# A change to a kernel

A Trainium2 kernel in Tile. Each change is traced through the code before it is run; then its result is given, and at the end why.

## The inputs

From the reference program:

~~~python
kernel_name = 'mk_gnn_preln_d1_gnn_r8_e6f850'
def setup_inputs(seed: int=0):
    np.random.seed(seed)
    _w = jnp.asarray
    def _rec_inputs():
        import jax
        import jax.numpy as jnp
        _gk = jax.random.key(seed)
        x = -0.000202 + 1 * jax.random.normal(jax.random.fold_in(_gk, 1), (12500, 128), jnp.float32)
        _s = jax.random.randint(jax.random.fold_in(_gk, 2), (200000,), 0, 12500, jnp.int32)
        _d = jax.random.randint(jax.random.fold_in(_gk, 3), (200000,), 0, 12500, jnp.int32)
        _loop = jnp.arange(12500, dtype=jnp.int32)
        src = jnp.concatenate([_s, _d, _loop])
        dst = jnp.concatenate([_d, _s, _loop])
        _o = jnp.argsort(dst, stable=True)
        src = src[_o]
        dst = dst[_o]
        edge_attr_20 = -8.62073e-06 + 0.999901 * jax.random.normal(jax.random.fold_in(_gk, 12), (412500, 20), jnp.float32)
        edge_weight = jax.random.uniform(jax.random.fold_in(_gk, 13), (412500,), jnp.float32, 0.0, 0.999999)
        return (x, src, dst, edge_attr_20, edge_weight)
    x, src, dst, edge_attr_20, edge_weight = _rec_inputs()
    def _L0_gnn_setup():
        import jax, jax.numpy as jnp
        import numpy as np
        N_ATOMS = 6250
        N_EDGES = 200000
        N_ATOM_BASIS = 128
        N_RBF = 20
        N_FILTERS = 128
        LOG2 = 0.6931471805599453
        def ssp(x):
            return jax.nn.softplus(x) - LOG2
        key = jax.random.key(seed)
        ks = jax.random.split(key, 16)
        x = jax.random.normal(ks[0], (N_ATOMS, N_ATOM_BASIS), dtype=jnp.float32)
        f_ij = jax.random.normal(ks[1], (N_EDGES, N_RBF), dtype=jnp.float32)
        rcut_ij = jax.random.uniform(ks[2], (N_EDGES,), dtype=jnp.float32)
        idx_i = jnp.sort(jax.random.randint(ks[3], (N_EDGES,), 0, N_ATOMS))
        idx_j = jax.random.randint(ks[4], (N_EDGES,), 0, N_ATOMS)
        s = lambda fi: 1.0 / np.sqrt(fi)
        W_in2f = jax.random.normal(ks[5], (N_ATOM_BASIS, N_FILTERS), dtype=jnp.float32) * s(N_ATOM_BASIS)
        W_f1 = jax.random.normal(ks[6], (N_RBF, N_FILTERS), dtype=jnp.float32) * s(N_RBF)
        b_f1 = jnp.zeros((N_FILTERS,), dtype=jnp.float32)
        W_f2 = jax.random.normal(ks[7], (N_FILTERS, N_FILTERS), dtype=jnp.float32) * s(N_FILTERS)
        b_f2 = jnp.zeros((N_FILTERS,), dtype=jnp.float32)
        W_o1 = jax.random.normal(ks[8], (N_FILTERS, N_ATOM_BASIS), dtype=jnp.float32) * s(N_FILTERS)
        b_o1 = jnp.zeros((N_ATOM_BASIS,), dtype=jnp.float32)
        W_o2 = jax.random.normal(ks[9], (N_ATOM_BASIS, N_ATOM_BASIS), dtype=jnp.float32) * s(N_ATOM_BASIS)
        b_o2 = jnp.zeros((N_ATOM_BASIS,), dtype=jnp.float32)
        return {'x': x, 'f_ij': f_ij, 'rcut_ij': rcut_ij, 'idx_i': idx_i, 'idx_j': idx_j, 'W_in2f': W_in2f, 'W_f1': W_f1, 'b_f1': b_f1, 'W_f2': W_f2, 'b_f2': b_f2, 'W_o1': W_o1, 'b_o1': b_o1, 'W_o2': W_o2, 'b_o2': b_o2}
    _L0_gnn_all = _L0_gnn_setup()
    _L0_gnn_in = {k: v for k, v in _L0_gnn_all.items() if k in ('W_in2f', 'W_f1', 'b_f1', 'W_f2', 'b_f2', 'W_o1', 'b_o1', 'W_o2', 'b_o2')}
    del _L0_gnn_all
    return {'x': x, 'src': src, 'dst': dst, 'edge_attr_20': edge_attr_20, 'edge_weight': edge_weight, 'L0_gnn_W_in2f': _L0_gnn_in['W_in2f'], 'L0_gnn_W_f1': _L0_gnn_in['W_f1'], 'L0_gnn_b_f1': _L0_gnn_in['b_f1'], 'L0_gnn_W_f2': _L0_gnn_in['W_f2'], 'L0_gnn_b_f2': _L0_gnn_in['b_f2'], 'L0_gnn_W_o1': _L0_gnn_in['W_o1'], 'L0_gnn_b_o1': _L0_gnn_in['b_o1'], 'L0_gnn_W_o2': _L0_gnn_in['W_o2'], 'L0_gnn_b_o2': _L0_gnn_in['b_o2']}
~~~

## The kernel

This version passes the check below. Parts that the changes do not touch are left out, as marked.

~~~python
from contextlib import ExitStack
import concourse.bass as bass
import concourse.tile as tile
from concourse import mybir
from concourse.ap import dram_disjoint_views
from concourse.masks import make_identity
from concourse._compat import with_exitstack
F32 = mybir.dt.float32
BF16 = mybir.dt.bfloat16
F16 = mybir.dt.float16
I32 = mybir.dt.int32
AF = mybir.ActivationFunctionType
ALU = mybir.AluOpType
PSUM = bass.MemoryType.PSUM
P = 128
TG = 16
CH = 512
NCHUNK = TG * P // CH
QT = CH // P
# ... lines 20 to 25 left out
WR = 32
UT = 6
BIG = float(1 << 11)
# ... lines 29 to 54 left out
):
    nc = tc.nc
    N, D = x.shape
    NG, _, RBF, _ = f_t.shape
    NT = NG * TG
# ... lines 60 to 62 left out
    parts = next(n for n in range(3, SUMT + 1) if SUMT % n == 0)
    const = ctx.enter_context(tc.tile_pool(name="const", bufs=1))
# ... lines 65 to 67 left out
    assert sum(SEGS) == NG
    NCH = ceil_div(n_edges, CH)
    class Segment:
        def __init__(self, k):
            self.g0 = sum(SEGS[:k])
            self.c0 = self.g0 * NCHUNK
            self.c1 = min((self.g0 + SEGS[k]) * NCHUNK, NCH)
            own = [c * CH * N // n_edges for c in (self.c0, self.c1)]
# ... lines 76 to 83 left out
            self.rows = self.row(NBLK)
            self.table = tc.dram_tile([self.rows, RW], F32, name=f"slots{k}")
            self.views = dram_disjoint_views(self.table[:, :], VIEWS + 1)
            self.clears = []
            self.cleared = self.c0 + (self.c1 - self.c0) // 2 if k == 0 else self.c0
# ... lines 89 to 92 left out
    def sbuf(name, shape, dtype=F32):
        return const.tile(shape, dtype, name=name)
    def spread(t, n):
        return t[:, None, :].to_broadcast([t.shape[0], n, P])
    QN = QT * P
    NQ = ceil_div(N, QN)
    NC = NG * NCHUNK
    NPART = ceil_div(NC, P)
    WP = 3 * WR
    tables = [(0, QN)]
    for q in range(NQ):
        start = max(0, q * QN - NEAR)
        tables.append((start, (q + 1) * QN + NEAR + P - start))
    table_of = []
    for c in range(NC):
        n = c * CH * N // n_edges
        table_of.append(0 if n < QN - NEAR - P else min(n // QN, NQ - 1) + 1)
    ident = sbuf("ident", [P, P])
    eps = sbuf("eps", [P, 1])
    half = sbuf("half", [P, 1])
    win, wf1, wf2, wo1, wo2 = (sbuf(n, [P, P]) for n in ("win", "wf1", "wf2", "wo1", "wo2"))
    bf1, nbf1, bo1 = (sbuf(n, [P, 1]) for n in ("bf1", "nbf1", "bo1"))
    bf2, bo2 = (sbuf(n, [P, P]) for n in ("bf2", "bo2"))
    before = sbuf("before", [P, P])
    spare = sbuf("spare", [P, 1])
    prow = sbuf("prow", [WP, 1])
    ones = sbuf("ones", [P, 1])
# ... lines 120 to 130 stand in the diff
    h3 = tc.dram_tile([NTILE * P, 3 * P], BF16, name="h3")
    h3_t = [tc.dram_tile([r, 3 * P], BF16, name=f"h3_{i}") for i, (_, r) in enumerate(tables)]
    rel_d = tc.dram_tile([NC, CH], BF16, name="rel_d")
    sums = tc.dram_tile([SUMT * P, P], F32, name="sums")
    segs = [Segment(k) for k in range(len(SEGS))]
    ln = ctx.enter_context(tc.tile_pool(name="ln", bufs=2))
    state = ctx.enter_context(tc.tile_pool(name="state", bufs=1))
    early_room = state.tile([P, NTILE * P], F32, name="early_room", tag="agg")
    parts_c = [(c0, min(P, NC - c0)) for c0 in range(0, NC, P)]
# ... lines 140 to 143 left out
    heads = [slice(0, FIRST), slice(FIRST, NC)]
    shifts = [sbuf(f"shift{i}", [1, h.stop - h.start], I32) for i, h in enumerate(heads)]
# ... lines 146 to 148 left out
    base, last_w, strays, kept_in = (early_row(k) for k in range(1, 5))
    def load_x(q):
        n = min(QT, NTILE - q * QT)
        full = min(n, N // P - q * QT)
        xb = ln.tile([P, QT, P], F32, name="xb")
        if full < n:
            nc.vector.memset(xb[:, full:n, :], 0.0)
            nc.sync.dma_start(xb[:N % P, full, :], x[q * QN + full * P:N, :])
        if full:
            nc.sync.dma_start(xb[:, :full, :], x[q * QN:q * QN + full * P, :]
                              .rearrange("(c p) f -> p c f", p=P))
        return xb
# ... lines 161 to 175 stand in the diff
        nc.vector.tensor_scalar(kept_in[:, h], strays[:, h], 0.0, None, op0=ALU.max)
        nc.vector.tensor_tensor(kept_in[:, h], kept_in[:, h], last_w[:, h], op=ALU.min)
        nc.vector.tensor_copy(shifts[i], kept_in[:, h])
        nc.vector.tensor_tensor(strays[:, h], strays[:, h], kept_in[:, h], op=ALU.not_equal)
        nc.vector.tensor_reduce(bad[:, NFLAG - 1 - i:NFLAG - i], strays[:, h],
                                axis=mybir.AxisListType.X, op=ALU.max)
    def part_load(k):
        c0, n = parts_c[k]
        nc.sync.dma_start(dc[k][:n, :], dst_c[c0:c0 + n, :])
    def relative(k):
        n = parts_c[k][1]
        d0 = ln.tile([P, 1], F32, name="d0")
        nc.vector.tensor_copy(d0[:n, :], dc[k][:n, 0:1])
        nc.vector.tensor_scalar(rel[:n, k, :], dc[k][:n, :], d0[:n, :], None, op0=ALU.subtract)
    def rel_store(k):
        c0, n = parts_c[k]
        nc.sync.dma_start(rel_d[c0:c0 + n, :], rel[:n, k, :])
    def ranges(psum):
        ends = ln.tile([P, 2, NPART], F32, name="ends", bufs=1)
        for i, op in enumerate((ALU.max, ALU.min)):
            for k in range(NPART):
                nc.vector.tensor_reduce(ends[:, i, k:k + 1], rel[:, k, :],
                                        axis=mybir.AxisListType.X, op=op)
# ... lines 199 to 204 stand in the diff
        nc.tensor.matmul(nbad, worst, ones, start=True, stop=True)
        nc.vector.tensor_copy(bad[:, NFLAG - 3:NFLAG - 2], nbad)
    def constants():
        early[0] = load_x(0)
        part_load(0)
        first_load(0)
        nc.sync.dma_start(win, w_in2f)
        for j in range(NCHUNK):
            nc.sync.dma_start(wf1[32 * j:32 * j + RBF, :], w_f1)
        nc.scalar.preload_act_table_set("natural_log_exp_and_others")
        nc.scalar.dma_start(bf1, b_f1[:, None])
# ... lines 216 to 222 stand in the diff
                       allow_small_or_imprecise_dtypes=True)
        nc.gpsimd.memset(after, 1.0)
        nc.gpsimd.affine_select(out=after, in_=after, compare_op=ALU.is_ge, fill=0.0, base=-1,
                                pattern=[[1, P]], channel_multiplier=-1)
        nc.gpsimd.memset(zero, 0.0)
        nc.gpsimd.memset(before, 1.0)
        nc.gpsimd.affine_select(out=before, in_=before, compare_op=ALU.is_ge, fill=0.0, base=-1,
# ... lines 230 to 243 stand in the diff
        nc.vector.tensor_copy(prow, prow_i)
        nc.vector.scalar_tensor_tensor(after, ident, BIG, after, op0=ALU.mult, op1=ALU.add)
# ... lines 246 to 268 stand in the diff
        if xb is None:
            xb = load_x(q)
            for _ in range(3):
                yield
        st = ln.tile([P, QT, 6], F32, name="st")
        mv = ln.tile([P, QT, 2], F32, name="mv")
# ... lines 275 to 277 left out
        rs = ln.tile([P, QT], F32, name="rs")
        nc.scalar.activation(rs[:, :n], mv[:, :n, 1], AF.Ln, bias=eps)
        nc.scalar.activation(rs[:, :n], rs[:, :n], AF.Exp, scale=-0.5)
        yield
        ve = ln.tile([P, QT], F32, name="ve")
        nc.vector.tensor_scalar(ve[:, :n], mv[:, :n, 1], EPS, -0.5, op0=ALU.add, op1=ALU.mult)
        r2 = ln.tile([P, QT], F32, name="r2")
# ... lines 285 to 291 left out
        yield
        xps = psum.tile([P, QT, P], F32, name="xps", tag="acc")
        for i in range(n):
            nc.tensor.transpose(xps[:, i, :], xb[:, i, :], ident)
        xT = ln.tile([P, QT, P], F32, name="xT")
        nc.scalar.activation(xT[:, :n, :], xps[:, :n, :], AF.Relu)
        yield
        hps = psum.tile([P, QT, P], F32, name="hps", tag="acc")
        for i in range(n):
            nc.tensor.matmul(hps[:, i, :], xT[:, i, :], win, start=True, stop=True)
        hb = ln.tile([P, QT, 3, P], BF16, name="hb")
        nc.scalar.activation(hb[:, :n, 0, :], hps[:, :n, :], AF.Copy)
        yield
        left = ln.tile([P, QT, P], F32, name="left")
        nc.vector.tensor_sub(left[:, :n, :], hps[:, :n, :], hb[:, :n, 0, :])
        nc.scalar.activation(hb[:, :n, 1, :], left[:, :n, :], AF.Copy)
        yield
        nc.vector.tensor_sub(hb[:, :n, 2, :], left[:, :n, :], hb[:, :n, 1, :])
        for (b, rows), table in zip(tables, h3_t):
            lo = max(0, b - q * QN) // P
            hi = min(n, (b + rows - q * QN) // P)
            if lo < hi:
# ... lines 314 to 317 left out
                if b + rows == QN:
                    yield
            if q == NQ - 1:
                for r in range(NTILE * P - b, rows, P):
# ... lines 322 to 326 left out
        yield
    def softplus_parts(a, r, z, bias):
        nc.scalar.activation(a, z, AF.Abs, bias=bias)
        nc.scalar.activation(r, z, AF.Relu, bias=bias)
# ... lines 331 to 333 left out
    def softplus_logs(a):
        nc.scalar.activation(a, a, AF.Exp, scale=-1.0)
        nc.scalar.activation(a, a, AF.Ln, bias=half, scale=0.5)
    def finish(t0, n, sT, quad, psum):
        n0 = t0 * P
        full = min(n, N // P - t0)
        rest = N - n0 - full * P if full < n else 0
        xo = quad.tile([P, QT, P], F32, name="xo", bufs=6)
        pieces = []
        if full:
            pieces.append((P, slice(0, full), slice(n0, n0 + full * P)))
        if rest:
            pieces.append((rest, slice(full, n), slice(n0 + full * P, N)))
        for p, cs, rows in pieces:
            nc.sync.dma_start(xo[:p, cs, :], x[rows, :].rearrange("(c p) f -> p c f", p=p))
        yield
        z = psum.tile([P, 2, CH], F32, name="z_out", tag="z")[:, 0, :n * P]
        nc.tensor.matmul(z, wo1, sT, start=True, stop=True)
        a_n = quad.tile([P, 2, CH], F32, name="a_out", tag="a", bufs=2)[:, 0, :n * P]
        r_n = quad.tile([P, 2, CH], F32, name="r_out", tag="r", bufs=3)[:, 0, :n * P]
        softplus_parts(a_n, r_n, z, bo1)
        softplus_logs(a_n)
        yield
        nc.vector.tensor_add(r_n, r_n, a_n)
        for p, cs, rows in pieces:
            xi = xo[:p, cs, :]
            nc.vector.tensor_add(xi, xi, spread(bo2[:p, :], xi.shape[1]))
        yield
        v = psum.tile([P, QT, P], F32, name="v_out", tag="v", bufs=3)
        for i in range(n):
            nc.tensor.matmul(v[:, i, :], r_n[:, i * P:(i + 1) * P], wo2, start=True, stop=True)
        yield
        for p, cs, rows in pieces:
            xi = xo[:p, cs, :]
            nc.vector.tensor_add(xi, xi, v[:p, cs, :])
        yield
        for p, cs, rows in pieces:
            nc.sync.dma_start(out[rows, :].rearrange("(c p) f -> p c f", p=p), xo[:p, cs, :])
    def anyway(edge, quad, psum):
        none = edge.tile([P, SUMT // parts * P], F32, name="none", bufs=1)
        nc.vector.memset(none, 0.0)
        rows = sums[:, :].rearrange("(p a c) f -> a p (c f)", p=P, a=parts)
        for a in range(parts):
            nc.sync.dma_start(rows[a], none)
        with tc.For_i(0, NG, 1) as g:
            f = edge.tile([P, CH], F32, name="f")
            for j in range(NCHUNK):
# ... lines 381 to 383 left out
            for name, t in (("src", src_t), ("dst", dst_t)):
                e = edge.tile([P, TG], I32, name=name)
                nc.sync.dma_start(e, t[:, bass.ds(g * TG, TG)])
                ends.append(e)
# ... lines 388 to 391 left out
            a = edge.tile([P, NCHUNK, CH], F32, name="a")
            r = edge.tile([P, NCHUNK, CH], F32, name="r")
            for c in range(NCHUNK):
                z = psum.tile([P, 2, CH], F32, name="z")[:, 0, :]
# ... lines 396 to 402 left out
            for t in range(TG):
                c, i = divmod(t, QT)
                nodes = psum.tile([P, P], F32, name="nodes")
                nc.tensor.transpose(nodes, src[:, t:t + 1].to_broadcast([P, P]), ident)
                same = quad.tile([P, P], F32, name="same")
# ... lines 408 to 413 left out
                one = slice(t, t + 1)
# ... lines 415 to 423 left out
                v = psum.tile([P, P], F32, name="v", bufs=3)
# ... lines 425 to 431 left out
                acc = psum.tile([P, P], F32, name="acc")
# ... lines 433 to 438 left out
        for t0 in range(0, NTILE, QT):
# ... lines 440 to 442 left out
            tps = psum.tile([P, QT, P], F32, name="t_out", tag="nodes")
# ... lines 444 to 447 left out
            for _ in finish(t0, n, sT[:, :n, :].rearrange("p c f -> p (c f)"), quad, psum):
                pass
    with tc.tile_pool(name="edge", bufs=2) as edge, tc.tile_pool(
        name="quad", bufs=3
    ) as quad, tc.tile_pool(name="psum", bufs=1, space=PSUM) as psum, tc.tile_pool(name="state_ps", bufs=1, space=PSUM) as state_ps:
        NB = 2
        SB = 8
# ... lines 455 to 459 left out
        def clear(seg):
            todo = []
            def put(b, e, low):
# ... lines 463 to 465 left out
                for q in range(0, 2 * (e - b), P):
                    n = min(P, 2 * (e - b) - q)
                    for r in range(low, half - low, ZN * ZR):
                        w = min(ZN * ZR, half - low - r)
                        todo.append((
                            v[q:q + n, r * RW:(r + w) * RW].rearrange("r (k f) -> r k f", f=ZR * RW),
                            zero[:n, None, :].to_broadcast([n, w // ZR, ZR * RW])))
# ... lines 473 to 476 left out
            for b in range(full, NBLK):
# ... lines 478 to 480 left out
                for r in range(2):
                    r0 = seg.row(b) + r * half + low
                    todo.append((seg.views[VIEWS][r0:r0 + n * ZR, :]
                                 .rearrange("(q c) f -> q (c f)", c=ZR), zero[:n, :]))
            return todo
        class Group:
            def __init__(self, g):
                self.g = g
                self.seg = next(s for s in segs if s.g0 * NCHUNK <= g * NCHUNK < s.c1)
                self.n = min(NCHUNK, NCH - g * NCHUNK)
                if g % NB == 0:
                    f = edge.tile([P, NB, CH], F32, name="f")
                    for j in range(NCHUNK):
# ... lines 494 to 498 left out
                if i % SB == 0:
                    w = min(SB, ceil_div(self.seg.c1, NCHUNK) - g) * TG
                    cols = slice(g * TG, g * TG + w)
# ... lines 502 to 507 left out
                self.at = slice(i % SB * TG, (i % SB + 1) * TG)
                if g == 0:
                    rel_store(0)
                self.rel = edge.tile([WP, NCHUNK, CH], BF16, name="rel", bufs=4)
                nc.sync.dma_start(self.rel, rel_d[g * NCHUNK:(g + 1) * NCHUNK, :][None, :, :]
                                  .to_broadcast([WP, NCHUNK, CH]))
# ... lines 514 to 516 left out
            def rows(self, c):
                k = self.g * NCHUNK + c
                t = table_of[k]
                i = int(k >= FIRST)
                at = k - heads[i].start
                self.near[c] = edge.tile([WP, P], BF16, name="near", bufs=8)
                start = nc.sync.value_load(shifts[i][0:1, at:at + 1], min_val=0,
                                           max_val=tables[t][1] - WR)
                nc.sync.dma_start(self.near[c], h3_t[t][bass.ds(start, WR), :]
                                  .rearrange("r (k f) -> (r k) f", f=P))
            def columns(self):
                if len(self.cols) == 3:
                    w, src_i, _ = self.cols
                    part = edge.tile([P, SB * TG], I32, name="part")
                    nc.vector.tensor_scalar(part[:, :w], src_i[:, :w], 7, None,
                                            op0=ALU.logical_shift_right)
                    blk = edge.tile([P, SB * TG], F32, name="blk")
                    nc.vector.tensor_copy(blk[:, :w], part[:, :w])
                    nc.vector.tensor_scalar(src_i[:, :w], src_i[:, :w], P - 1, None,
                                            op0=ALU.bitwise_and)
                    place = edge.tile([P, SB * TG], F32, name="place")
                    nc.vector.tensor_copy(place[:, :w], src_i[:, :w])
                    seg = self.seg
                    row = edge.tile([P, 2, SB * TG], F32, name="row_of")
                    for i in range(2):
                        r = row[:, i, :w]
                        nc.vector.tensor_scalar(r, blk[:, :w], float(i - seg.b0), 0.0,
                                                op0=ALU.add, op1=ALU.max)
                        nc.vector.tensor_scalar(r, r, float(seg.b1 - seg.b0), float(P),
                                                op0=ALU.min, op1=ALU.mult)
                        nc.vector.scalar_tensor_tensor(r, blk[:, :w], float(seg.T * P), r,
                                                       op0=ALU.mult, op1=ALU.add)
                    row_t = row[:, :, :w].rearrange("p i (c t) -> p i c t", t=QT)
                    start = edge.tile([P, SB * TG], F32, name="start")
                    start_t = start[:, :w].rearrange("p (c t) -> p c t", t=QT)
                    nc.vector.tensor_copy(start_t[:, :, 0], row_t[:, 0, :, 0])
                    nc.vector.tensor_add(start_t[:, :, 1:3], row_t[:, 0, :, 1:3],
                                         row_t[:, 1, :, 1:3])
                    for t, half in ((1, -1.0), (2, 0.0)):
                        nc.vector.tensor_scalar(start_t[:, :, t], start_t[:, :, t], 0.5,
                                                seg.T * P / 2 + half, op0=ALU.mult, op1=ALU.add)
                    nc.vector.tensor_scalar(start_t[:, :, 3], row_t[:, 1, :, 3],
                                            seg.T * P - 1.0, None, op0=ALU.add)
                    self.cols += [blk, place, start]
                self.rcut, self.blk, self.place, self.start = (t[:, self.at] for t in self.cols[2:])
            def hidden(self, c):
                z = psum.tile([P, 2, CH], F32, name="z")
                for k in range(2):
                    rows = slice(32 * (c + k), 32 * (c + k) + RBF)
                    nc.tensor.matmul(z[:, k, :], wf1[rows, :], self.f[rows, :],
                                     start=True, stop=True)
                a = quad.tile([P, 2, CH], F32, name="a", bufs=2)
                nc.scalar.activation(a, z, AF.Abs, bias=bf1)
                nc.scalar.activation(a, a, AF.Exp, scale=-1.0)
                self.pair[c] = z, a
            def hidden_log(self, c):
                _, a = self.pair[c]
                nc.scalar.activation(a, a, AF.Ln, bias=half, scale=0.5)
            def hidden_end(self, c):
                z, a = self.pair[c]
                r = quad.tile([P, 2, CH], F32, name="r")
                nc.vector.scalar_tensor_tensor(r, z, nbf1, a, op0=ALU.max, op1=ALU.add)
                self.pair[c] = r
            def blocks(self, c):
                inb = quad.tile([P, QT, NBLK], F16, name="inb")
                nc.vector.tensor_tensor(
                    inb, count_ps[:, None, :NBLK].to_broadcast([P, QT, NBLK]),
                    self.blk[:, c * QT:(c + 1) * QT, None].to_broadcast([P, QT, NBLK]),
                    op=ALU.is_equal)
                self.inb[c] = inb.rearrange("p t b -> p (t b)")
            def rank(self, c):
                seg = self.seg
                if c == 0:
                    self.top = edge.tile([P, TG], F32, name="top")
                    self.slot = edge.tile([P, TG], I32, name="slot", bufs=4)
                k = self.g * NCHUNK + c
                if k > seg.c0:
                    self.pass_on()
                if k == seg.cleared and k > seg.c0:
                    used = self.used()
                    self.limit(6 * len(segs), ALU.is_gt, seg.low, used[:, :, :NBLK - 1])
                    self.limit(6 * len(segs) + 1, ALU.is_gt, seg.low_last, used[:, :, NBLK - 1:])
                nc.tensor.matmul(free, after, self.inb[c], start=k == seg.c0, stop=False,
                                 skip_group_check=True)
                kept["inb"] = self.inb[c]
            def rank_end(self, c):
                nc.vector.tensor_reduce(self.top[:, c * QT:(c + 1) * QT], free_v,
                                        axis=mybir.AxisListType.X, op=ALU.max)
                seg = self.seg
                if self.g * NCHUNK + c == seg.c1 - 1:
                    self.pass_on()
                    i = 6 * segs.index(seg)
                    used = self.used()
                    self.limit(i, ALU.is_lt, seg.low, used[:, :, :NBLK - 1])
                    self.limit(i + 1, ALU.is_lt, seg.low_last, used[:, :, NBLK - 1:])
                    both = used.rearrange("p (r t) b -> p r t b", t=2)
                    nc.vector.tensor_add(both[:, :, 0, :], both[:, :, 0, :], both[:, :, 1, :])
                    for b0, b1 in ((0, seg.b0), (seg.b0, seg.b1), (seg.b1, NBLK)):
                        i += 1
# ... lines 616 to 629 stand in the diff
                                 skip_group_check=True)
            def used(self):
                used = state.tile([1, QT, NBLK], F32, name="used")
                nc.vector.tensor_copy(used.rearrange("p t b -> p (t b)"), free[0:1, :])
                return used
            def limit(self, k, op, bound, used):
# ... lines 636 to 638 left out
                nc.vector.tensor_scalar(bad[:, k:k + 1], ext, float(bound), None, op0=op)
            def window(self, c):
                at = quad.tile([WP, CH], BF16, name="at")
                nc.vector.tensor_tensor(at, prow_ps.to_broadcast([WP, CH]), self.rel[:, c, :],
                                        op=ALU.is_equal)
                self.at_w = at
# ... lines 645 to 653 stand in the diff
            def value(self, c, v):
                r = self.pair[c // 2 * 2][:, c % 2, :]
                for i in range(QT):
                    nc.tensor.matmul(v[:, i, :], r[:, i * P:(i + 1) * P], wf2,
                                     start=False, stop=True, skip_group_check=True)
                return v
            def pick(self, c, at, ps):
                near = self.near.pop(c)
                for i in range(QT):
                    nc.tensor.matmul(ps[:, i, :], at[:, i * P:(i + 1) * P], near,
                                     start=i == 0, stop=i == QT - 1, skip_group_check=True)
            def picked(self, c, ps):
                hg = quad.tile([P, QT, P], F32, name="hg", bufs=2)
# ... lines 667 to 671 left out
            def message(self, c, v, hg):
                if c % 2 == 0:
                    kept["o"] = quad.tile([P, 2 * QT, RW], F32, name="o", bufs=4)
# ... lines 675 to 679 left out
                for i in range(QT):
                    j = c * QT + i
                    put = nc.gpsimd.indirect_dma_start(
                        out=views[j % VIEWS],
                        out_offset=bass.IndirectOffsetOnAxis(ap=self.slot[:, j:j + 1], axis=0),
# ... lines 685 to 687 left out
                    if i == 0 and self.g * NCHUNK + c == self.seg.cleared:
# ... lines 689 to 694 left out
        class Collect:
            def __init__(self, seg):
                self.seg = seg
                self.units = []
                b = 0
                while b < NBLK:
                    T = seg.tiles(b)
                    n = next(n for n in (4, 2, 1) if n == 1 or n * T <= UT and b % n == 0
# ... lines 703 to 705 left out
                    self.units += [(b, n, t0, t1 - t0) for t0, t1 in zip(cuts, cuts[1:])]
                    b += n
                self.m, self.to, self.acc, self.done, self.kept = {}, {}, {}, [], []
            def load(self, u):
                if u >= len(self.units):
                    return
                b, nb, t0, nt = self.units[u]
                T, r = self.seg.tiles(b), self.seg.row(b)
                m = edge.tile([P, UT, RW], F32, name="m", bufs=5)
# ... lines 715 to 720 left out
            def compare(self, u):
                _, nb, _, nt = self.units[u]
                n = nb * nt
                to = edge.tile([P, UT, P], F32, name="to", bufs=3)
                nc.vector.tensor_tensor(to[:, :n, :], count_ps[:, None, :].to_broadcast([P, n, P]),
                                        self.m[u][:, :n, P:].to_broadcast([P, n, P]),
                                        op=ALU.is_equal)
                self.to[u] = to
            def add(self, u):
                b0, nb, t0, nt = self.units[u]
                m, to = self.m.pop(u), self.to.pop(u)
                for j in range(nb * nt):
                    b, t = b0 + j // nt, t0 + j % nt
                    i = b % QT
                    if i == 0 and t == 0:
                        self.acc[b // QT] = psum.tile([P, QT, P], F32, name="acc")
                    nc.tensor.matmul(self.acc[b // QT][:, i, :], m[:, j, :P], to[:, j, :],
                                     start=t == 0, stop=t == self.seg.tiles(b) - 1)
                    if t == self.seg.tiles(b) - 1 and (i == QT - 1 or b == NBLK - 1):
                        self.done.append(b)
                        owed.append(self)
            def ends(self, u):
                b0, nb, t0, nt = self.units[u]
                b = b0 + nb - 1
                return t0 + nt == self.seg.tiles(b) and (b % QT == QT - 1 or b == NBLK - 1)
            def keep(self):
                for b in self.done:
# ... lines 748 to 750 left out
                        kept["agg"] = state.tile([P, NBLK, P], F32, name="agg")
                    sums_b = kept["agg"][:, b0:b + 1, :]
                    if self.seg is segs[0]:
                        nc.scalar.activation(sums_b, acc[:, :b + 1 - b0, :], AF.Copy)
                    else:
                        nc.vector.tensor_add(sums_b, sums_b, acc[:, :b + 1 - b0, :])
# ... lines 757 to 793 stand in the diff
            for c in owed:
                c.keep()
            owed.clear()
            if has(k + 1):
                g, c = of(k + 1)
                vs[k + 1] = g.value(c, bs.pop(k + 1))
                ps = psum.tile([P, QT, P], F32, name="picked", tag="v", bufs=3)
                g.pick(c, ats.pop(k + 1), ps)
            if has(k + 2):
                bs[k + 2] = of(k + 2)[0].bias(of(k + 2)[1])
            if has(k + 1):
# ... lines 805 to 830 stand in the diff
        AHEAD = 3
        clears = [(seg, d) for seg in segs for d in clear(seg)]
        due = [seg.cleared - 20 if seg is segs[0] else seg.c0 - 10 for seg in segs]
        todo = [sum(seg is s for s, _ in clears) for seg in segs]
        t0, i = 0, 0
        while i < len(segs):
            j = max(range(i, len(segs)), key=lambda j: sum(todo[i:j + 1]) / (due[j] - t0))
            n = sum(todo[i:j + 1])
            for m in range(n):
                zeros.setdefault(t0 + m * (due[j] - t0) // n, []).append(clears.pop(0))
            t0, i = due[j], j + 1
        at = [seg.c1 + 9 for seg in segs[:-1]]
        work = [sum(seg.tiles(b) for b in range(NBLK)) for seg in segs[:-1]]
        end = NCH + 6
        rate = {}
        while len(rate) < len(at):
            n = len(at) - len(rate)
            j = max(range(n), key=lambda j: sum(work[j:n]) / (end - at[j]))
            for i in range(j, n):
                rate[i] = sum(work[j:n]) / (end - at[j])
            end = at[j]
        pos = 0.0
        todo = []
        for i, c in enumerate(collects[:-1]):
            for u, (_, nb, _, nt) in enumerate(c.units):
                pos = max(pos, at[i])
                todo.append((int(pos), c, u))
                pos += nb * nt / rate[i]
        i, k = 0, todo[0][0]
        units[k] = [todo[0][1:]]
        while i < len(todo):
            k += 1
            while i < len(todo) and todo[i][0] < k:
                if i + 1 < len(todo):
                    units.setdefault(k, []).append(todo[i + 1][1:])
                else:
                    units.setdefault(k, [])
                i += 1
                if todo[i - 1][1].ends(todo[i - 1][2]):
                    break
        def rest():
# ... lines 872 to 879 stand in the diff
                if k + 1 < NPART:
                    part_load(k + 1)
                yield
                yield
                rel_store(k)
                for _ in range(4):
# ... lines 886 to 901 stand in the diff
            constants()
            nc.scalar.activation(count_ps, places, AF.Copy)
# ... lines 904 to 917 stand in the diff
                for c, u in now:
                    if u == 0:
# ... lines 920 to 933 stand in the diff
            worst = state.tile([1, 1], F32, name="worst")
            nc.vector.tensor_reduce(worst, bad, axis=mybir.AxisListType.X, op=ALU.max)
            nc.vector.tensor_copy(flag, worst)
            last = collects[-1]
            outs = []
            for b in range(0, NBLK, QT):
                n = min(QT, NBLK - b)
                sT = kept["agg"][:, b:b + n, :].rearrange("p c f -> p (c f)")
                outs.append(finish(b, n, sT, quad, psum))
            def go(q):
                if 0 <= q < NQ:
                    next(outs[q], None)
# ... lines 946 to 950 left out
            for u in range(len(last.units)):
                last.load(u + AHEAD)
                if u + 1 < len(last.units):
# ... lines 954 to 973 left out
    with tc.If(missed > 0):
        with tc.tile_pool(name="any_e", bufs=2) as edge, tc.tile_pool(
            name="any_q", bufs=2
        ) as quad, tc.tile_pool(name="any_ps", bufs=1, space=PSUM) as psum:
            anyway(edge, quad, psum)
_WEIGHTS = ["W_in2f", "W_f1", "b_f1", "W_f2", "b_f2", "W_o1", "b_o1", "W_o2", "b_o2"]
def kernel(**inputs):
    import numpy as np
    import concourse.bacc as bacc
    from concourse.bass_utils import run_bass_kernel_spmd
# ... lines 984 to 988 left out
    def padded(a, spread=0):
        more = np.arange(pad, dtype=a.dtype) * spread % x.shape[0]
# ... lines 991 to 995 left out
    f_t = f_t.reshape(-1, NCHUNK, CH, n_rbf).transpose(0, 1, 3, 2)
# ... lines 997 to 1007 left out
    args = [
        nc.dram_tensor(f"in_{k}", a.shape, mybir.dt.from_np(a.dtype), kind="ExternalInput").ap()
        for k, a in arrays.items()
    ]
    args.append(nc.dram_tensor("out_0", x.shape, F32, kind="ExternalOutput").ap())
# ... lines 1013 to 1016 left out
~~~

## The check

Each version is built for the chip and then run in the instruction-level simulator with its race detector on. The run must end, and the outputs must be finite and agree with the reference within bounds. A version can fail by a data race, a semaphore race, a deadlock, NaN or inf, wrong values, a read of memory that it has not written, or a refusal by the build. The simulator fills memory that was never written with NaN and refuses most reads of bytes that still belong to an earlier tile. Tile gives a tile its slot at its first write; tiles of one tag take their slots in the order in which the code first writes them, while other ready work may be reordered; a deadlock over slots is found when the kernel is built. The race detector takes semaphore waits and drains, with what follows from them, as order. Queue order serves between TensorE's matmuls and transposes, except in the row-tile case below; on another engine it does not order a compute instruction's write after an earlier compute instruction's read, whatever the distance. It also counts as data races, when nothing orders them, two engines on one PSUM bank and 32-partition quadrant, reads included; two matmuls from different row tiles of one tiling mode into one bank and quadrant; and two Pool instructions in which different Q7 cores both read or both write the same 16 partitions, the cores being counted from each operand's start partition. A wait on an engine's compute instruction covers its earlier compute instructions. Most reads of SBUF or PSUM bytes last written under another tensor's name are refused, padding included.

## Change 1, to the kernel above

~~~diff
--- before.py
+++ after.py
@@ -120,11 +120,9 @@
     flag = sbuf("flag", [1, 1], I32)
     after = sbuf("after", [P, P], F16)
     rest_of = sbuf("rest_of", [P, P], F16)
-    ones_b = sbuf("ones_b", [P, P], BF16)
     turn = sbuf("turn", [P, NCHUNK, QT])
     places = sbuf("places", [P, P])
     bf12 = sbuf("bf12", [P, P])
-    bf2_p = sbuf("bf2_p", [3, P], BF16)
     zero = sbuf("zero", [P, ZR * RW])
     bad = sbuf("bad", [1, NFLAG])
     none = sbuf("none", [P, 3 * P], BF16)
@@ -161,15 +159,16 @@
     def first_load(i):
         h = heads[i]
         nc.sync.dma_start(first[:, h], dst_c[h, 0:1].rearrange("c o -> o c"))
-    def bounds(i):
+    def bounds(i, engine):
         h = heads[i]
         c0 = h.start
         while c0 < h.stop:
             t = table_of[c0]
             c1 = next((c for c in range(c0, h.stop) if table_of[c] != t), h.stop)
-            nc.gpsimd.memset(base[:, c0:c1], float(tables[t][0]))
-            nc.gpsimd.memset(last_w[:, c0:c1], float(tables[t][1] - WR))
+            engine.memset(base[:, c0:c1], float(tables[t][0]))
+            engine.memset(last_w[:, c0:c1], float(tables[t][1] - WR))
             c0 = c1
+            yield
     def shift(i):
         h = heads[i]
         nc.vector.tensor_sub(strays[:, h], first[:, h], base[:, h])
@@ -199,6 +198,8 @@
                 yield
         nc.vector.tensor_scalar(ends[:, 0, :], ends[:, 0, :], float(WR), None, op0=ALU.is_ge)
         nc.vector.tensor_scalar(ends[:, 1, :], ends[:, 1, :], 0.0, None, op0=ALU.is_lt)
+        while quads:
+            yield
         worst = ln.tile([P, 1], F32, name="worst_rel", bufs=1)
         nc.vector.tensor_reduce(worst, ends, axis=mybir.AxisListType.XY, op=ALU.max)
         nbad = psum.tile([P, QT, P], F32, name="nbad", tag="acc")[:1, 0, :1]
@@ -216,7 +217,8 @@
         nc.scalar.dma_start(wf2, w_f2)
         nc.scalar.dma_start(bf2, b_f2[None, :].to_broadcast([P, P]))
         make_identity(nc, ident)
-        bounds(0)
+        for _ in bounds(0, nc.gpsimd):
+            pass
         prow_i = early_room[:WP, rows_at + 5 * NC:rows_at + 5 * NC + 1].bitcast(I32)
         nc.gpsimd.iota(prow_i, pattern=[[0, 1]], base=0, channel_multiplier=43)
         nc.gpsimd.iota(places, pattern=[[1, P]], base=0, channel_multiplier=0,
@@ -230,14 +232,12 @@
                                 pattern=[[-1, P]], channel_multiplier=1)
         nc.gpsimd.iota(spare, pattern=[[1, 1]], base=N, channel_multiplier=1,
                        allow_small_or_imprecise_dtypes=True)
-        bounds(1)
         nc.vector.memset(eps, EPS)
         nc.vector.memset(half, 0.5)
         nc.vector.memset(bad, 0.0)
         nc.vector.memset(rel[:, NPART - 1, :], 0.0)
         nc.vector.memset(ones, 1.0)
         nc.vector.memset(none, 0.0)
-        nc.vector.memset(ones_b, 1.0)
         for t in range(QT):
             nc.vector.memset(turn[:, :, t:t + 1], -1.0 if t % 2 else 1.0)
         nc.vector.tensor_scalar(prow_i, prow_i, 7, None, op0=ALU.logical_shift_right)
@@ -246,23 +246,16 @@
         nc.vector.tensor_scalar(rest_of, after, -1.0, 1.0, op0=ALU.mult, op1=ALU.add)
     def biases(psum):
         nc.vector.tensor_scalar(nbf1, bf1, -1.0, None, op0=ALU.mult)
-        left = ln.tile([1, P], F32, name="bf2_left", bufs=1)
         b12 = psum.tile([P, QT, P], F32, name="b12", tag="acc")[:, 0, :]
         nc.tensor.matmul(b12, bf1.to_broadcast([P, P]), wf2, start=True, stop=True)
         nc.vector.tensor_add(bf12, b12, bf2)
-        nc.vector.tensor_copy(left, bf12[0:1, :])
-        for k in range(3):
-            part = ln.tile([1, P], BF16, name="bf2_part", bufs=3)
-            nc.vector.tensor_copy(part, left)
-            if k < 2:
-                nc.vector.tensor_sub(left, left, part)
-            nc.sync.dma_start(bf2_p[k:k + 1, :], part)
     def late_loads():
         nc.sync.dma_start(wo1, w_o1)
         nc.sync.dma_start(wo2, w_o2)
         nc.sync.dma_start(bo1, b_o1[:, None])
         nc.sync.dma_start(bo2, b_o2[None, :].to_broadcast([P, P]))
     early = {}
+    quads = []
     def make_h(q, psum):
         n = min(QT, NTILE - q * QT)
         xb = early.pop(q, None)
@@ -616,14 +609,14 @@
                         if b0 < b1:
                             self.limit(i + 1, ALU.is_gt, seg.tiles(b0) * P // 2,
                                        both[:, :, 0, b0:b1])
-                if c == self.n - 1:
-                    w = self.n * QT
-                    top = self.top[:, :w]
+                if c == self.n - 1 or self.g == 0:
+                    w = slice(c * QT if self.g == 0 else 0, (c + 1) * QT)
+                    top = self.top[:, w]
                     nc.vector.scalar_tensor_tensor(top, top, -BIG,
-                                                   turn.rearrange("p c t -> p (c t)")[:, :w],
+                                                   turn.rearrange("p c t -> p (c t)")[:, w],
                                                    op0=ALU.add, op1=ALU.mult)
-                    nc.vector.tensor_add(top, top, self.start[:, :w])
-                    nc.vector.tensor_scalar(self.slot[:, :w], top, 0.0, float(seg.rows - 1),
+                    nc.vector.tensor_add(top, top, self.start[:, w])
+                    nc.vector.tensor_scalar(self.slot[:, w], top, 0.0, float(seg.rows - 1),
                                             op0=ALU.max, op1=ALU.min)
             def pass_on(self):
                 nc.tensor.matmul(free, rest_of, kept["inb"], start=False, stop=False,
@@ -645,9 +638,9 @@
             def bias(self, c):
                 v = psum.tile([P, QT, P], F32, name="v", bufs=3)
                 if self.g * NCHUNK + c < 2:
-                    nc.tensor.matmul(v.rearrange("p t f -> p (t f)"), ones_b[:3, :],
-                                     spread(bf2_p, QT), start=True, stop=False,
-                                     skip_group_check=True)
+                    nc.tensor.matmul(v.rearrange("p t f -> p (t f)"),
+                                     ones[0:1, :].to_broadcast([1, P]), spread(bf12[0:1, :], QT),
+                                     start=True, stop=False, skip_group_check=True)
                 else:
                     nc.scalar.activation(v, spread(bf12, QT), AF.Copy)
                 return v
@@ -757,37 +750,54 @@
                     self.kept.append((b0, b + 1 - b0, sums_b.rearrange("p c f -> p (c f)")))
                 self.done = []
         groups = {}
+        NEXT = table_of.index(1) - 1
         LG, LW, LR, LZ = 12, 6, 6, 4
         def of(k):
             return groups[k // NCHUNK], k % NCHUNK
         hgs, ats, vs, bs = {}, {}, {}, {}
         summed = []
         owed = []
+        made = {}
+        def part(name, upto, make):
+            for j in range(made.get(name, -1) + 1, min(upto, NCH - 1) + 1):
+                make(*of(j))
+                made[name] = j
+        def pairs(make):
+            return lambda g, c: None if c % 2 else make(g, c)
+        def rows(g, c):
+            g.rows(c)
+        def blocks(g, c):
+            if c == 0:
+                g.columns()
+            g.blocks(c)
+        def hidden(g, c):
+            g.hidden(c)
+        def hidden_log(g, c):
+            g.hidden_log(c)
+        def hidden_end(g, c):
+            g.hidden_end(c)
+        def window(g, c):
+            g.window(c)
+            ats[g.g * NCHUNK + c] = g.at_w
+        def group(j):
+            if j not in groups and j < NG:
+                groups[j] = Group(j)
+        def ranks(j):
+            if 0 <= j < NCH:
+                g, c = of(j)
+                g.rank(c)
+                yield
+                g.rank_end(c)
         def step(k, units=()):
             def has(j):
                 return 0 <= j < NCH
-            j = k + LG
-            if has(j) and j % NCHUNK == 0:
-                groups[j // NCHUNK] = Group(j // NCHUNK)
-            if has(k + LW):
-                g, c = of(k + LW)
-                g.rows(c)
+            group((k + LG) // NCHUNK)
+            part("rows", min(k + LW, 2 * k + 3, NEXT if k < NEXT - 3 else NCH), rows)
             for c, u in units:
                 c.load(u + AHEAD)
-            j = k + LR + 1
-            if has(j):
-                g, c = of(j)
-                if c == 0:
-                    g.columns()
-                g.blocks(c)
-            j = k + LZ - 2
-            if has(j) and j % 2 == 0:
-                g, c = of(j)
-                g.hidden_end(c)
-            if has(k + 2):
-                g, c = of(k + 2)
-                g.window(c)
-                ats[k + 2] = g.at_w
+            part("blocks", min(k + LR + 1, 2 * k + 1), blocks)
+            part("end", min(k + LZ - 2, made.get("log", -1)), pairs(hidden_end))
+            part("window", k + 2 if k > 0 else k + 1, window)
             if has(k):
                 g, c = of(k)
                 g.message(c, vs.pop(k), hgs.pop(k))
@@ -805,26 +815,20 @@
                 hgs[k + 1] = g.picked(c, ps)
             for c, u in units:
                 c.compare(u)
-            j = k + LR
-            if has(j):
-                g, c = of(j)
-                g.rank(c)
-            j = k + LZ
-            if has(j) and j % 2 == 0:
-                g, c = of(j)
-                g.hidden(c)
-            j = k + LZ - 1
-            if has(j) and j % 2 == 0:
-                g, c = of(j)
-                g.hidden_log(c)
+            upto = max(made["rank"], min(k + LR, 2 * k + 1))
+            ready = [ranks(j) for j in range(made["rank"] + 1, upto + 1)]
+            made["rank"] = upto
+            for r in ready[:1]:
+                next(r, None)
+            part("hidden", k + LZ, pairs(hidden))
+            part("log", k + LZ - 1, pairs(hidden_log))
             for c, u in units:
                 if summed:
                     summed[0].add(summed[1])
                 summed[:] = c, u
-            j = k + LR
-            if has(j):
-                g, c = of(j)
-                g.rank_end(c)
+            for r in ready:
+                for _ in r:
+                    pass
         zeros = {}
         units = {}
         collects = [Collect(seg) for seg in segs]
@@ -872,8 +876,7 @@
             first_load(1)
             part_load(1)
             late_loads()
-            for _ in range(3):
-                yield
+            yield from bounds(1, nc.vector)
             shift(1)
             for k in range(1, NPART):
                 relative(k)
@@ -886,16 +889,14 @@
                     yield
             yield from ranges(psum)
         def side():
-            h = []
+            others = rest()
             for i in range(1000):
                 if i % 9 == 0 and 2 + i // 9 < NQ:
-                    h.append(make_h(2 + i // 9, psum))
-                if i == 5:
-                    h.append(rest())
-                for m in list(h):
+                    quads.append(make_h(2 + i // 9, psum))
+                for m in list(quads):
                     if next(m, 1):
-                        h.remove(m)
-                if not h and i > 5:
+                        quads.remove(m)
+                if i >= 5 and next(others, 1) and not quads:
                     return
                 yield
         with tc.manual_schedule():
@@ -904,14 +905,29 @@
             nc.scalar.activation(prow_ps, prow, AF.Copy)
             h = [make_h(q, psum) for q in range(2)]
             next(h[0])
+            next(h[0])
             relative(0)
             shift(0)
+            group(0)
+            early[1] = load_x(1)
             next(h[0])
+            part("hidden", 0, hidden)
+            part("blocks", 0, blocks)
             next(h[0])
+            ready = ranks(0)
+            next(ready)
+            next(h[0])
+            part("log", 0, hidden_log)
+            next(ready, None)
+            made["rank"] = 0
+            next(h[0])
+            part("rows", 1, rows)
+            biases(psum)
+            part("end", 0, hidden_end)
+            bs[0] = groups[0].bias(0)
+            group(1)
             aside = side()
-            start = {-9: (1, 0), -7: (2, 0), -6: (0, 1), -5: (1, 1)}
-            start |= {k: (0, 1) for k in range(-4, 1)}
-            for k in range(-LG, max(NCH, max(units) + 1)):
+            for k in range(-1, max(NCH, max(units) + 1)):
                 for seg, d in zeros.get(k, ()):
                     seg.clears.append(nc.sync.dma_start(*d).ins.name)
                 now = units.get(k, ())
@@ -920,14 +936,9 @@
                         for i in range(AHEAD):
                             c.load(i)
                 step(k, now)
-                if k == -LG:
-                    early[1] = load_x(1)
-                for m, n in zip(h, start.get(k, (0, 0))):
-                    for _ in range(n):
-                        next(m, None)
-                if k == -6:
-                    biases(psum)
-                if k >= 0:
+                for m in h:
+                    next(m, None)
+                if k > NEXT - 3:
                     next(aside, None)
             summed[0].add(summed[1])
             summed[0].keep()
~~~

### Trace

1. Hunks in order.
- a. Drops const tiles `ones_b` and `bf2_p`.
- b. `bounds` becomes a generator with an engine argument; it writes `base` and `last_w` in `early_room` (tag "agg").
- c. `ranges` waits on `quads` before `worst` and `nbad` (PSUM tag "acc").
- d. `bounds(0)` is drained on GpSimd; `bounds(1)` and the `ones_b` memset leave `constants`.
- e. `biases` loses `left`, `part` and three DMAs.
- f. New list `quads`.
- g. `rank_end` writes `slot` per chunk for group 0.
- h. `bias` for chunks 0 and 1 becomes an fp32 matmul of `ones[0:1]` with `bf12[0:1]` into tag "v".
- i. `step` is rebuilt on `part`, `ranks`, `group`, `NEXT`.
- j. `rest` runs `bounds(1, nc.vector)`; `side` is rebuilt.
- k. New prologue; the loop starts at k = -1; `aside` starts at k > NEXT - 3.

2. NEXT. `table_of[c]` is 0 while c·512·12500 // 412500 < 384 - NEAR, about 15.5·c. NEAR and FIRST are left out. NEAR 128 gives index 17 and NEXT 16; NEAR 64 gives NEXT 20.

3. Yields of `make_h(0)`, with `xb` taken from `early`. Lines 275-277 and 285-291 are left out. Printed yields: after `rs`, before `xps`, after `xT`, after `hb[...0]`, after `hb[...1]`, then the one under `if b + rows == QN`, which holds for table 0 = (0, QN) and follows the store to `h3_t[0]`. The prologue calls `next(h[0])` six times (two, then four singles) before `part("rows", 1, rows)`. The sixth reaches the table 0 store exactly. The old schedule gave 3 + 1 + 2 = 6 by k = -7, with `rows(0)` at k = -6, so six is the count in the passing code too. `rows(0)` and `rows(1)` read `h3_t[0]` after its write, and `shifts[0]` comes from the earlier `shift(0)`.

4. PSUM tag "acc", one slot. Order: `xps`(0) at the third next, read by the Relu in the same stretch. `hps`(0) at the fourth, last read by `tensor_sub(left...)` at the fifth. `b12` follows the sixth and is read at once by `tensor_add(bf12, b12, bf2)`. `h[1]` starts at the end of k = -1: `xps` at k = 1, `hps` at k = 2, freed at k = 3, stores at k = 4. Nothing else takes "acc" then. In `side`, quads start nine trips apart and each takes 3 + 5 + 1 yields, with `hps` held over trips 6 to 7 only. `nbad` now waits until `quads` is empty. On that trip `next(others, 1)` runs `ranges` to its end, returns 1, and `side` returns, so `nbad` is emitted.

5. Step k = -1 by hand. `group(2)` is built. rows: min(5, 1) = 1, done. blocks: min(6, -1), nothing. end: min(1, log 0) = 0, done. window up to k + 1 = 0 sets `ats[0]`. `has(0)`: `bs.pop(0)` exists from the prologue, after `hidden_end(0)` has set `pair[0]` to `r`; `ats.pop(0)` exists; `near[0]` exists. `bs[1]` is made. rank: upto max(0, -1) = 0. hidden up to 3 builds pair 2, log up to 2 follows it.

6. Step k = 0. `group(3)`; rows to 3; blocks to 1; end min(2, 2) = 2; window to 1. `message(0)` reads `slot[:, 0:4]`, written in the prologue by `rank_end(0)` with w = slice(0, 4). `value(1)` uses `pair[0]`. Rank 1 runs. hidden(4) takes tag "z" after `hidden_end(2)` released it earlier in this step; log stays at 3, which is odd.

7. Steps 1 to 7. k = 1: blocks 2, 3; end capped at made log 3; window 2, 3; ranks 2, 3; log 4. k = 2: blocks 4, 5; end(4), then hidden(6). Each z is freed before the next is written. Ranks reach 2k + 1: 1, 3, 5, 7, 9, 11 at k = 5, then k + 6. Blocks reach 11 at k = 5 and 13 at k = 6. `inb` has three slots: at k = 1 inb 1 is kept for `pass_on`, with 2 and 3 new, three live. At k = 6 inb 11, 12, 13 are live, also three. At k = 7 inb 14 takes the slot of 11, read by `pass_on` in rank(12) during k = 6. Group 1's `slot` is written at rank_end(7), k = 3, before message(4) at k = 4. Group 0's slot for chunk c is written by step c - 1 at the latest. Each `rank_end` precedes the next `rank` in trace order, since the first generator is drained first.

8. Tag "at", three slots: at k = 1, at 2 and 3 are written and at 2 is picked; at k = 2, at 4 joins at 3. Two live. Tag "near", eight slots: rows reach k + 6 while pick(k + 1) comes later in the step, six live.

9. Tags "rel" (bufs 4) and "f" (bufs 2, two groups each). Groups 0 to 3 exist by k = 0; group 4 comes at k = 4, as in the old code, after window(3) at k = 1 and hidden(6) at k = 2. Both slots are free in trace order. `group` tests `j < NG` = 202 with NCH = 806, so group 201 has two chunks and group 202 is never built.

10. Tag "v", three slots. Old order of allocation: bias0, bias1, picked0, bias2, picked1. New order: bias0, picked0, bias1, picked1, bias2, picked2, bias3. This matters because ScalarE seeds chunks from 2 on, and the Trainium skill, PSUM — Partial Sum Buffer, states that such writes leave the written bits alone, so `value` with `start=False` adds only where bits are set. With slots A, B, C: bias0 A, picked0 B, bias1 C, picked1 B (picked0 freed by picked(0), before message(0) frees bias0), bias2 A. Bank A was written whole by the matmul of bias0, bank B by pick(0): `start` on i = 0 clears the bank, and the four matmuls set all 512 columns. bias3 also lands on a fully written bank. All three banks have had full matmul writes before the first ScalarE seed. That each tile gets a whole bank follows from 512 fp32 per tile.

11. The new bias matmul. Stationary `ones[0:1, :].to_broadcast([1, P])` is fp32 with step 0, the form of `bf1.to_broadcast([P, P])` in `b12`. Moving is `[1, 4, 128]` fp32, 512 columns, both from partition 0; output one bank. `ones` is set in `constants`, `bf12` in `biases` just before. K = 1 runs on row tile 0, as K = 3 did. The following `value` matmuls are full-array, another tiling mode, so the row-tile rule does not apply. `hidden` uses other row tiles but writes the "z" banks. Precision is fp32, no worse than three bf16 parts.

12. Tables beyond 0. rows is capped at NEXT while k < NEXT - 3; the first row on table 1 is traced at k = NEXT - 3. Table 1 starts at 0 and has QN + NEAR + P rows, below 2·QN, so it needs h0 and h1, stored by k = 4. `aside` begins at k = NEXT - 2 instead of 0. Table 2 is first needed at chunk 33, step 27, and needs quad 2, stored about eight trips after step NEXT - 2: step 22 for NEXT 16, step 26 for NEXT 20. Later tables come every 33 chunks against nine steps a quad.

13. `rest` begins at trip 5, step NEXT + 3. `bounds(1)` yields once per table run, about 25, so `shift(1)` falls near step NEXT + 28. `shifts[1]` is first read at step FIRST - 6. FIRST is left out, so the margin cannot be formed. `rel_store(1)` follows two trips later, near step 50, and group 32 needs it at step 116; later parts take six trips against 128 chunks. `late_loads` feed `finish` only. The memsets and `shift(1)` share VectorE, and the tile framework places the waits from trace order. `early_room` stays in use until about step 130, before the first collect is likely to take "agg"; SEGS is left out.

14. Weighing. No printed line gives a fault. The riskiest new access is the ScalarE-seeded bank of bias2, closed by the full 512-column matmul of bias0. The open margins are FIRST against the later `shift(1)` and NEAR against table 2. The forecast is a pass.

Verdict before the run: it passes the check (chance of passing: 66 in 100).

### Result

The version passed the check.

## Why change 1 passed

A near version deadlocked:

~~~text
DeadlockException: Deadlock detected!
Tile nbad_5851 (needed by I-5852, InstMatmult from kernel.py::204) is waiting for a slot of tag 'acc' of pool 'psum' (bufs=1); all of that tag's slots are held by hps_5788.
If the tiles on a line above must be live at the same time, raise bufs= for their tag or give some of them another tag.
  line 1023, in kernel: with tile.TileContext(nc) as tc:
~~~

From that version to this one:

~~~diff
--- before.py
+++ after.py
@@ -199,4 +199,6 @@
         nc.vector.tensor_scalar(ends[:, 0, :], ends[:, 0, :], float(WR), None, op0=ALU.is_ge)
         nc.vector.tensor_scalar(ends[:, 1, :], ends[:, 1, :], 0.0, None, op0=ALU.is_lt)
+        while quads:
+            yield
         worst = ln.tile([P, 1], F32, name="worst_rel", bufs=1)
         nc.vector.tensor_reduce(worst, ends, axis=mybir.AxisListType.XY, op=ALU.max)
@@ -254,4 +256,5 @@
         nc.sync.dma_start(bo2, b_o2[None, :].to_broadcast([P, P]))
     early = {}
+    quads = []
     def make_h(q, psum):
         n = min(QT, NTILE - q * QT)
@@ -887,14 +890,12 @@
             yield from ranges(psum)
         def side():
-            h = []
+            others = rest()
             for i in range(1000):
                 if i % 9 == 0 and 2 + i // 9 < NQ:
-                    h.append(make_h(2 + i // 9, psum))
-                if i == 5:
-                    h.append(rest())
-                for m in list(h):
+                    quads.append(make_h(2 + i // 9, psum))
+                for m in list(quads):
                     if next(m, 1):
-                        h.remove(m)
-                if not h and i > 5:
+                        quads.remove(m)
+                if i >= 5 and next(others, 1) and not quads:
                     return
                 yield
~~~

The weakest place is PSUM tag "acc", which has one slot (`psum` pool, bufs=1) and is taken in turn by `xps`, `hps`, `b12`, `nbad` and, by its name, the `acc` tile of `Collect.add`. The rule comes from the message: a tile of a one-slot tag cannot be written while an earlier tile of that tag still has a reader that must come after it. `make_h` holds `hps` across a `yield`; its last reader is `nc.vector.tensor_sub(left[:, :n, :], hps[:, :n, :], ...)` on the next trip.

In the near version the end of `ranges` evidently fell on that trip: `nbad_5851` waited for the slot held by `hps_5788`. The message does not name the rest of the cycle. Likely the `tensor_copy` out of `nbad` stood on VectorE ahead of the `tensor_sub` that frees `hps`. The build found the cycle, so no program existed.

The kernel before the change had the same unguarded `side`. There `rest` waited `range(3)` instead of `yield from bounds(1, nc.vector)`, so `nbad` likely fell on another trip; only timing protected it.

Here `while quads: yield` holds `worst` and `nbad` until `quads.remove(m)` has dropped every `make_h`, so every reader of `hps` is traced first. `side` returns only once `next(others, 1)` gives 1, so `nbad` is still emitted before `side` returns. The simulator pass settles nothing about the chip.

The trace in hindsight. Step 4 decided it: "`nbad` now waits until `quads` is empty".

Step 4's count holds: the printed yields are 3 + 5 + 1, nine (three after the load; after `rs`, before `xps`, after `xT`, after each of the two `hb` copies; and the last). `hps` lives on trips 6 to 7 counted from zero, and the next `xps` comes at 14. A quad is removed on its trip 9, after the next one is appended, so `quads` first empties after quad 24, on trip 207.

False in step 10: "Old order of allocation: bias0, bias1, picked0, bias2, picked1". In `step` the `picked` tile of k + 1 comes before `bias` of k + 2, so the old order was bias0, picked0, bias1, picked1, bias2, the same as the new one. Step 13's "about step 130" is not borne out by the printed lines: `rest` ends its reads after about 5 + 25 + 36 + 14 = 80 trips, near step NEXT + 78. Step 4 left out the `acc` tile of `Collect.add`; `while quads` does not guard against it, and that margin rests on unprinted SEGS.

Step 12 rests on guessed NEAR, step 13 on unprinted FIRST and SEGS, steps 3 and 4 on no yields in left-out lines, step 10 on an assumed slot rotation. The pass settles, for the simulator, the margins of FIRST against `shift(1)` and NEAR against table 2.

To carry over. When a change shifts the timing of interleaved generators that share a one-slot PSUM tag, list for each tile the trips between its first write and its last reader, and check that a line or, failing that, a counted margin of trips keeps every other tile of that tag out of that span.
